# Two tanh-gated cross-attention layers with expert feed-forward stages over 4096 tokens

A Trainium2 kernel in raw Bass, and a series of changes to it. Each change is traced through the code, then its result is given.

The kernel records instructions into one `Line` per engine, and each `put` with a signal returns a mark, the semaphore count reached so far; a later `put` waits on the marks that exist when its Python code runs. In `attention`, 32 items in 8 chunks of 4 pass through `scores`, `shift_rows`, `weights` (three items later), `gate`, `out_part`, `normalise` and `out_project`. `prep_k` and `prep_q` are generators advanced by `step()` once per `r`, four times per item; they split the projections into BF16 parts, store them to DRAM and load them into `kop` and `qop`, rings of `RING` = 3 chunk slots. `free[("qop", c % RING)]` holds the `logit_T` mark of the newest `weights` call on a slot and is what a reload of that slot waits for. Routing, expert and dense feed-forward stages follow, with `fence()` closing each attention layer.

## The inputs

The reference program's inputs, by name, type and shape:

~~~text
x: float32 [32, 128, 128]
ctx_1024: float32 [32, 120, 128]
fside_BxSxS2_0: float32 [32, 128, 120]
mask_BxSxS2_ik1: int32 [32, 128, 120]
mask_1x1xSxS2_bk1: bool [1, 1, 128, 120]
g_xattn: float32 [2]
g_ffn: float32 [2]
L0_xattn_wq_k: float32 [128, 128]
L0_xattn_wq_b: float32 [128]
L0_xattn_wk_k: float32 [128, 128]
L0_xattn_wk_b: float32 [128]
L0_xattn_wv_k: float32 [128, 128]
L0_xattn_wv_b: float32 [128]
L0_xattn_wo_k: float32 [128, 128]
L0_xattn_wo_b: float32 [128]
L0_ffn_Wg: float32 [128, 8]
L0_ffn_W1: float32 [8, 128, 512]
L0_ffn_b1: float32 [8, 512]
L0_ffn_W2: float32 [8, 512, 128]
L0_ffn_b2: float32 [8, 128]
L1_xattn_w_q: float32 [128, 128]
L1_xattn_b_q: float32 [128]
L1_xattn_w_k: float32 [128, 128]
L1_xattn_b_k: float32 [128]
L1_xattn_w_v: float32 [128, 128]
L1_xattn_b_v: float32 [128]
L1_xattn_w_o: float32 [128, 128]
L1_xattn_b_o: float32 [128]
L1_ffn_Wg: float32 [8, 128]
L1_ffn_W1: float32 [8, 512, 128]
L1_ffn_b1: float32 [8, 512]
L1_ffn_Wo: float32 [128, 256]
L1_ffn_bo: float32 [128]
~~~

## The kernel

This version passes the check below. Parts that the changes do not touch are left out, as marked.

~~~python
from contextlib import ExitStack
import concourse.bass as bass
from concourse import mybir
B, S, S2, D = 32, 128, 120, 128
H = 16
DH = D // H
E = 8
HID0 = 512
HID1 = 256
TOPK = 2
TOKENS = B * S
CAP = -(-TOKENS * TOPK * 105 // (E * 100))
SLOTS = E * CAP
CB = 4
NCH = B // CB
CT = CB * S
CK = CB * S2
RING = 3
PAIRS = H // 2
HALF = 64
Q_SLOTS = (0, 1, 2, 0, 1, 0)
K_SLOTS = (0, 0, 0, 1, 1, 2)
SLOT_ROWS = 6 * DH
SHIFT_ROW = SLOT_ROWS
SPARE = HALF - SLOT_ROWS
EPS_LN = 1e-5
EPS_GATE = 1e-9
SCALE = 1.0 / float(DH) ** 0.5
NEG_ADD = -998244352.0
NEG_SET = -float(2 ** 100)
SKIP = float(2 ** 20)
ALU = mybir.AluOpType
ACT = mybir.ActivationFunctionType
# ... lines 34 to 39 left out
AX_X = mybir.AxisListType.X
class Signal:
    def __init__(self, handle):
        self.handle, self.value = handle, 0
class Line:
    def __init__(self):
        self.items = []
    def put(self, emit, after=(), sig=None, by=1):
        self.items.append((emit, tuple(after), sig, by))
        if sig is None:
            return None
        sig.value += by
        return (sig, sig.value)
    def play(self, eng):
        waited = {}
        for emit, after, sig, by in self.items:
            for mark in after:
                if mark is not None and waited.get(id(mark[0]), 0) < mark[1]:
                    eng.wait_ge(mark[0].handle, mark[1])
                    waited[id(mark[0])] = mark[1]
            ins = emit(eng) if emit is not None else None
            if sig is not None:
                ins.then_inc(sig.handle, by)
def flamingo(nc, t, out, scratch):
    top = ExitStack()
    pe, act, dve, pool, sp = Line(), Line(), Line(), Line(), Line()
    signals = {}
    def sig(name):
        if name not in signals:
            signals[name] = Signal(top.enter_context(nc.semaphore(name)))
        return signals[name]
    def sb(stack, name, shape, dt=F32):
        return stack.enter_context(nc.sbuf_tensor(name, shape, dt))
    def load(name, dst, src, after=(), line=None):
        return (line or sp).put(lambda e: e.dma_start(dst, src), after, sig(name), 16)
    def fence():
        marks = [(s, s.value) for s in signals.values() if s.value]
        for line in (pe, act, dve, pool, sp):
            line.put(None, marks)
    x = sb(top, "x_rows", [S, B, D])
# ... lines 80 to 104 left out
    ps = top.enter_context(nc.psum_tensor("psum", [128, 8, 512], F32))
    ps_b = ps.bitcast(BF16) if hasattr(ps, "bitcast") else None
    for name, dst, src in (("ld_w", wq, "wq"), ("ld_w", wk, "wk"), ("ld_w", wv, "wv"), ("ld_w", wo, "wo"),
                           ("ld_w", cols, "cols"), ("ld_w", ident, "ident"), ("ld_w", cbf, "cbf"),
# ... lines 109 to 113 left out
    x_in, ctx_in = [], []
    for c0, c1 in ((0, 1), (1, NCH)):
        for c in range(c0, c1):
            x_in.append(load(f"ld_x{c0}", x[:, c0 * CB:c1 * CB, :], t["x"][:, c0 * CB:c1 * CB, :]) if c == c0 else x_in[-1])
            ctx_in.append(load(f"ld_c{c0}", ctxT[:, c0 * CK:c1 * CK], t["ctxT"][:, c0 * CK:c1 * CK]) if c == c0 else ctx_in[-1])
    act.put(lambda e: e.activation(tg_x[:, :], g_in[:, 0:2], ACT.Tanh), [weights_in], sig("tanh"))
    tanh_done = act.put(lambda e: e.activation(tg_f[:, :], g_in[:, 2:4], ACT.Tanh), (), sig("tanh"))
# ... lines 121 to 128 left out
    MISC = (6, 7)
    def misc_bank():
        k = misc["n"] % 2
        misc["n"] += 1
        return k, ps[:, MISC[k], :]
    ln = {}
    def layernorm(who, slot, c, ready):
# ... lines 136 to 139 left out
            agg = dve.put(lambda e, b=b: e.bn_aggr(m_v[:, b, :], st[:, b, :]), [m, ln.get(("shift", who))], sig("ln_aggr"))
        ln[("agg", who)] = agg
        yield
        ops = [
            lambda e: e.tensor_scalar(r_s[:, 0, :], m_v[:, :, 1], EPS_LN, None, ALU.add),
            lambda e: e.tensor_tensor(r_s[:, 1, :], r_s[:, 0, :], half_c[:, :], ALU.pow),
            lambda e: e.tensor_tensor(r_s[:, 2, :], r_s[:, 1, :], r_s[:, 1, :], ALU.mult),
            lambda e: e.tensor_tensor(r_s[:, 3, :], r_s[:, 2, :], r_s[:, 0, :], ALU.mult),
            lambda e: e.tensor_scalar(r_s[:, 2, :], r_s[:, 3, :], -0.5, 1.5, ALU.mult, ALU.add),
            lambda e: e.tensor_tensor(r_s[:, 4, :], r_s[:, 1, :], r_s[:, 2, :], ALU.mult),
            lambda e: e.tensor_tensor(r_s[:, 5, :], r_s[:, 4, :], m_v[:, :, 0], ALU.mult),
            lambda e: e.tensor_scalar(r_s[:, 5, :], r_s[:, 5, :], -1.0, None, ALU.mult),
        ]
        r = [agg, ln.get(("norm", who)), const_done]
        for op in ops:
            r = [pool.put(op, r, sig("ln_rstd"))]
        ln[("shift", who)] = r[0]
        yield
        for b in range(CB):
            norm = act.put(lambda e, b=b: e.activation(xn[:, slot, b, :], x[:, c * CB + b, :], ACT.Identity,
                                                       bias=r_s[:, 5, b:b + 1], scale=r_s[:, 4, b:b + 1]),
                           r + [ln.get(("rows_free", slot))], sig("ln_norm"))
        ln[("norm", who)] = norm
        yield
        m, bank = misc_bank()
        for b in range(CB):
            tr = pe.put(lambda e, b=b: e.transpose(bank[:, b * S:(b + 1) * S], xn[:, slot, b, :], ident[:, :]),
                        [norm, misc["free"][m], weights_in], sig("ln_T"))
        ln[("rows_free", slot)] = tr
        ln[("T", who)] = misc["free"][m] = act.put(lambda e: e.copy(xnT[:, who, :], bank), [tr, ln.get(("T_free", who))], sig("ln_T_out"))
        yield
    def finish(task):
        for _ in task:
            pass
    def attention(l, bring, after_chunk):
        mem = ExitStack()
        buf = lambda name, shape, dt=F32: sb(mem, f"{name}{l}", shape, dt)
        v_rows = buf("v_rows", [S2, 2, CB, D])
        full = buf("full", [D, 2, CT])
        parts = buf("parts", [D, 2, 3, CT], BF16)
        qop = buf("q_operand", [128, RING, PAIRS, CT], BF16)
        kop = buf("k_operand", [128, RING, PAIRS, 2, CK], BF16)
        neg = buf("neg_rows", [S, 2, CB, S2], BF16)
        negT = buf("neg_cols", [S2, 2, CB, S], BF16)
        shift = buf("shift", [S, 2, H])
        rest = buf("shift_rest", [S, 2, H])
        sparts = buf("shift_parts", [S, 2, 3, H], BF16)
        spT = buf("shift_parts_T", [3 * H, 2, S], BF16)
        expT = buf("exp_T", [S2, 2, H, S])
# ... lines 189 to 192 left out
        if l == 0:
            m_in = buf("mask_in", [S, CB, S2], I32)
            mT_in = buf("maskT_in", [S2, CB, S], I32)
            gT = buf("group_T", [S2, 2, CB, S])
            expG = buf("exp_G", [S2, 2, H, S])
        else:
            m_in = buf("mask_in", [S, S2], U8)
            mT_in = buf("maskT_in", [S2, S], U8)
        q_dram, k_dram, s_dram = scratch["q"], scratch["k"], scratch["shift"]
        n = lambda name: name
        z = []
        for r in range(RING):
            line = (dve, pool)[r % 2]
            z.append(line.put(lambda e, r=r: e.memset(kop[:, r].rearrange("p a b c -> p (a b c)").bitcast(U32), 0), (), sig(n(f"zero{r % 2}_"))))
        ones_in = []
        for r in range(RING):
            for i in range(2):
                m = load(n("ones_row"), kop[HALF * i + SHIFT_ROW:HALF * i + SHIFT_ROW + 3, r, :, i, :],
                         t["ones"][0:3], [z[r]])
        ones_in = m
        a = pool.put(lambda e: e.memset(vx[:], 0.0), (), sig(n("spread0")))
        a = pool.put(lambda e: e.memset(onesx[:], 0.0), (), sig(n("spread0")))
        for g in range(4):
            spread = pool.put(lambda e, g=g: e.memset(onesx[:, g, 8 * g:8 * g + 8], 1.0), [a], sig(n("spread1")))
        free = {}
        q_ready, k_ready, v_ready, neg_ready, g_ready = {}, {}, {}, {}, {}
        def masks(c):
            k = c % 2
            if l == 1:
                if c == 0:
                    a = load(n("mask"), m_in[:], t["mask1"])
                    a = load(n("mask"), mT_in[:], t["mask1T"])
                    pool.put(lambda e: e.tensor_scalar(neg[:, 0, 0, :], m_in[:], NEG_SET, None, ALU.mult), [a], sig(n("neg")))
                    neg_ready[0] = pool.put(lambda e: e.tensor_scalar(negT[:, 0, 0, :], mT_in[:], NEG_SET, None, ALU.mult), (), sig(n("neg")))
                neg_ready[c] = neg_ready[0]
                return
            sl = slice(c * CB, (c + 1) * CB)
            a = load(n("mask"), m_in[:], t["mask0"][:, sl, :], [free.get("m_in")])
            a = load(n("mask"), mT_in[:], t["mask0T"][:, sl, :], [free.get("m_in")])
            g_ready[c] = load(n(f"group{k}_"), gT[:, k], t["groupT"][:, sl, :], [free.get(("g", k))])
            pool.put(lambda e: e.tensor_scalar(neg[:, k], m_in[:], -NEG_ADD, NEG_ADD, ALU.mult, ALU.add),
                     [a, free.get(("neg", k))], sig(n("neg")))
            neg_ready[c] = free["m_in"] = pool.put(
                lambda e: e.tensor_scalar(negT[:, k], mT_in[:], -NEG_ADD, NEG_ADD, ALU.mult, ALU.add),
                [free.get(("negT", k))], sig(n("neg")))
        def split(k, width, made, dram, slots, name):
            f, p = full[:, k, 0:width], parts[:, k, :, 0:width]
            a = act.put(lambda e: e.copy(p[:, 0, :], f), [made, free.get(("parts", k))], sig(n("part0")))
            yield
            a = pool.put(lambda e: e.tensor_tensor(f, f, p[:, 0, :], ALU.subtract), [a], sig(n("left")))
            yield
            a = act.put(lambda e: e.copy(p[:, 1, :], f), [a], sig(n("part1")))
            yield
            a = pool.put(lambda e: e.tensor_tensor(p[:, 2, :], f, p[:, 1, :], ALU.subtract), [a], sig(n("left")))
            free[("full", k)] = a
            yield
            for slot in slots:
                part = Q_SLOTS[slot] if k == 0 else K_SLOTS[slot]
                w = load(n(f"{name}_out"), dram[:, slot], p[:, part, :], [a])
            free[("parts", k)] = live[("split", k)] = w
        def project(c, which, src, src_ready, w, bias_col, scale, width):
            m, bank = misc_bank()
            k = which
            mm = pe.put(lambda e: e.matmul(bank[:, 0:width], w[:, l, :], src, start=True, stop=True),
                        [src_ready, misc["free"][m], weights_in], sig(n("project")))
            made = misc["free"][m] = act.put(
                lambda e: e.activation(full[:, k, 0:width], bank[:, 0:width], ACT.Identity,
                                       bias=cols[:, bias_col:bias_col + 1], scale=scale), [mm, free.get(("full", k)), cols_done], sig(n("projected")))
            return mm, made
        def prep_q(c):
            yield from bring(c)
            yield from layernorm(0, 0, c, x_ready[c])
            mm, made = project(c, 0, xnT[:, 0, :], ln[("T", 0)], wq, 2 * l, SCALE, CT)
            ln[("T_free", 0)] = mm
            for b in range(CB):
                xb = pool.put(lambda e, b=b: e.tensor_tensor(x[:, c * CB + b, :], x[:, c * CB + b, :], bo[:, l, :], ALU.add),
                              [ln[("norm", 0)], bo_done], sig(n("x_bias")))
            x_biased[c] = xb
            yield
            yield from split(0, CT, made, q_dram[c], range(3), "q")
            w = live[("split", 0)]
            r = c % RING
            for i in range(2):
                of_head = q_dram[c].rearrange("(t i) s d n -> i (s d) t n", i=2)[i]
                for s0, s1, src0 in ((0, 3, 0), (3, 5, 0), (5, 6, 0)):
                    load(n(f"q_in{r}_"), qop[HALF * i + s0 * DH:HALF * i + s1 * DH, r, :, :],
                         of_head[src0 * DH:(src0 + s1 - s0) * DH], [w, free.get(("qop", r))])
                q_ready[c] = load(n(f"q_in{r}_"), qop[HALF * i + SLOT_ROWS:HALF * (i + 1), r, :, :], t["zeros"])
        def prep_k(c):
            mm, made = project(c, 1, ctxT[:, c * CK:(c + 1) * CK], ctx_in[c], wk, 2 * l + 1, 1.0, CK)
            yield
            yield from split(1, CK, made, k_dram[c], range(6), "k")
            w = live[("split", 1)]
            r = c % RING
            for i in range(2):
                of_head = k_dram[c].rearrange("(t i) s d n -> i (s d) t n", i=2)[i]
                k_ready[c] = load(n(f"k_in{r}_"), kop[HALF * i:HALF * i + SLOT_ROWS, r, :, i, :], of_head,
                                  [w, free.get(("qop", r)), ones_in, z[r]])
        def prep_v(c):
            m, bank = misc_bank()
            for b in range(CB):
                mm = pe.put(lambda e, b=b: e.matmul(bank[0:S2, b * D:(b + 1) * D], ctxT[:, (c * CB + b) * S2:(c * CB + b + 1) * S2],
                                                    wv[:, l, :], start=True, stop=True),
                            [misc["free"][m], ctx_in[c]], sig(n("v_project")))
            v_ready[c] = misc["free"][m] = dve.put(
                lambda e: e.tensor_tensor(v_rows[:, c % 2], bank[0:S2, :].rearrange("p (b d) -> p b d", b=CB),
                                          bv[0:S2, l:l + 1, :].broadcast_to([S2, CB, D]), ALU.add),
                [mm, free.get(("v", c % 2))], sig(n("v_rows")))
        BANK_S, BANK_T, BANK_AV = 0, 1, 5
        live = {}
        def scores(i, r):
            c, b = divmod(i, CB)
            k = 0 if l == 1 else c % 2
            bb = 0 if l == 1 else b
            bank = ps[:, BANK_S, 0:4 * S2].rearrange("p (h k) -> p h k", h=4)
            pe.put(lambda e: e.matmul(bank, ident_b, neg[:, k, bb:bb + 1, :].broadcast_to([S, 4, S2]), start=True, stop=False),
                   [free.get("S"), neg_ready[c], q_ready[c], k_ready[c]])
            for u in range(2):
                pt = 2 * r + u
                mm = pe.put(lambda e, u=u, pt=pt: e.matmul(bank[:, 2 * u:2 * u + 2, :], qop[:, c % RING, pt, b * S:(b + 1) * S],
                                                           kop[:, c % RING, pt, :, b * S2:(b + 1) * S2], start=False, stop=(u == 1)),
                            (), sig(n("score")) if u == 1 else None)
            mx = free["S"] = dve.put(lambda e: e.tensor_reduce(shift[:, i % 2, 4 * r:4 * r + 4], bank, AX_X, ALU.max, negate=True),
                                     [mm, free.get(("shift", i % 2))], sig(n("row_max")))
            free[("neg", c % 2)] = mm
            if r == 3:
                live[("scored", i)] = mm
                k2 = i % 2
                sp_ = sparts[:, k2]
                order = lambda a: a.rearrange("p (t i) -> p i t", i=2)
                by_part = sp_.rearrange("p s h -> p (s h)").rearrange("p (i s t) -> p i s t", i=2, s=3)
                to = lambda j: by_part[:, :, j, :]
                a = pool.put(lambda e: e.tensor_scalar(to(0), order(shift[:, k2]), 1.0, None, ALU.mult), [mx, free.get(("sparts", k2))], sig(n("shift_part")))
                a = pool.put(lambda e: e.tensor_tensor(order(rest[:, k2]), order(shift[:, k2]), to(0), ALU.subtract), [a], sig(n("shift_part")))
                a = pool.put(lambda e: e.tensor_scalar(to(1), order(rest[:, k2]), 1.0, None, ALU.mult), [a], sig(n("shift_part")))
                a = pool.put(lambda e: e.tensor_tensor(to(2), order(rest[:, k2]), to(1), ALU.subtract), [a], sig(n("shift_part")))
                free[("shift", k2)] = live[("sparts", i)] = a
        def shift_rows(i):
            c, b = divmod(i, CB)
            k2 = i % 2
            m, bank = misc_bank()
            bank_b = bank[0:3 * H, 0:S // 2].bitcast(BF16)
            tr = free[("sparts", k2)] = pe.put(lambda e: e.transpose(bank_b, sparts[:, k2].rearrange("p s h -> p (s h)"), ident_b),
                                               [live[("sparts", i)], misc["free"][m]], sig(n("shift_T")))
            cp = misc["free"][m] = act.put(lambda e: e.copy(spT[:, k2, :], bank_b), [tr, free.get(("spT", k2))], sig(n("shift_T_out")))
            w = free[("spT", k2)] = load(n(f"shift_out{k2}_"), s_dram[i], spT[:, k2, :], [cp])
            for par in range(2):
                src = s_dram[i][par * 3 * PAIRS:(par + 1) * 3 * PAIRS, :].rearrange("(s t) q -> s t q", s=3)
                live[("shift", i)] = load(n(f"shift_in{i % 4}_"), qop[HALF * par + SHIFT_ROW:HALF * par + SHIFT_ROW + 3, c % RING, :, b * S:(b + 1) * S],
                                          src, [w, live[("scored", i)]])
        def weights(i, p):
            c, b = divmod(i, CB)
            k = 0 if l == 1 else c % 2
            bb = 0 if l == 1 else b
            for half in range(2):
                bank = ps[0:S2, BANK_T + 2 * p + half, :]
                pe.put(lambda e, bank=bank: e.matmul(bank.rearrange("p (h q) -> p h q", h=4), ident_b[0:S2, 0:S2],
                                                     negT[:, k, bb:bb + 1, :].broadcast_to([S2, 4, S]), start=True, stop=False),
                       [free.get(("T", p)), live[("shift", i)]])
                for u in range(4):
                    h = 8 * p + 4 * half + u
                    mm = pe.put(lambda e, bank=bank, u=u, h=h: e.matmul(
                        bank[:, u * S:(u + 1) * S], kop[:, c % RING, h // 2, h % 2, b * S2:(b + 1) * S2],
                        qop[:, c % RING, h // 2, b * S:(b + 1) * S], start=False, stop=(u == 3)),
                        (), sig(n("logit_T")) if half == 1 and u == 3 else None)
            free[("negT", c % 2)] = mm
            free[("qop", c % RING)] = mm
            k2 = i % 2
            src = ps[0:S2, BANK_T + 2 * p:BANK_T + 2 * p + 2, :].rearrange("p a (h q) -> p (a h) q", h=4)
            ex = free[("T", p)] = act.put(lambda e: e.activation(expT[:, k2, 8 * p:8 * p + 8, :], src, ACT.Exp),
                                          [mm, free.get(("expT", k2))], sig(n("exp")))
            live[("exp", i, p)] = ex
        def gate(i, p):
            if l == 1:
                return
            c, b = divmod(i, CB)
            k2 = i % 2
            for line, name, h0, h1 in ((dve, "gate_v", 8 * p, 8 * p + 6), (pool, "gate_p", 8 * p + 6, 8 * p + 8)):
                live[(name, i, p)] = line.put(lambda e, h0=h0, h1=h1: e.tensor_tensor(
                    expG[:, k2, h0:h1, :], expT[:, k2, h0:h1, :], gT[:, c % 2, b:b + 1, :].broadcast_to([S2, h1 - h0, S]), ALU.mult),
                    [live[("exp", i, p)], g_ready[c], free.get(("expG", k2))], sig(n(name)))
            if b == CB - 1 and p == 1:
                free[("g", c % 2)] = live[("gate_v", i, 1)]
                free[("g2", c % 2)] = live[("gate_p", i, 1)]
        def spread_v(i):
            c, b = divmod(i, CB)
            dst = vx[:, i % 2, :]
            dst = bass.AP(dst.tensor, dst.offset, [list(dst.ap[0]), [128, 4], [40, 4], [1, DH]])
            a = pool.put(lambda e: e.tensor_scalar(dst, v_rows[:, c % 2, b, :].rearrange("p (j g d) -> p j g d", j=4, g=4), 1.0, None, ALU.mult),
                         [v_ready[c], spread, free.get(("vx", i % 2))], sig(n("spread_v")))
            live[("vx", i)] = a
            free[("v", c % 2)] = a
        def out_part(i, g_lo, g_hi, den):
            k2 = i % 2
            src = expT if den or l == 1 else expG
            for g in range(g_lo, g_hi):
                for j in range(4):
                    h = 4 * j + g
                    lhs = onesx[:, g, :] if den else vx[:, k2, h * 32:(h + 1) * 32]
                    dst = ps[32 * j:32 * j + 32, BANK_AV, (S if den else 0):(2 * S if den else S)]
                    after = [live[("exp", i, 0)], live[("exp", i, 1)], live[("vx", i)], free.get("AV")]
                    if not den and l == 0:
                        after += [live[(nm, i, p)] for nm in ("gate_v", "gate_p") for p in range(2)]
                    mm = pe.put(lambda e, lhs=lhs, dst=dst, h=h, g=g: e.matmul(dst, lhs, src[:, k2, h, :],
                                                                         start=(g == 0 and not den), stop=(g == 3),
                                                                         skip_group_check=True),
                                after, sig(n("av")) if (g == 3 and j == 3) else None)
            if den:
                free[("expT", k2)] = mm
                live[("den", i)] = mm
            else:
                free[("vx", k2)] = mm
                free[("expG", k2)] = mm
        def normalise(i):
            a = dve.put(lambda e: e.reciprocal(rden[:], ps[:, BANK_AV, S:2 * S]), [live[("den", i)], free.get("rden")], sig(n("rden")))
            live[("oT", i)] = free["AV"] = free["rden"] = dve.put(
                lambda e: e.tensor_tensor(oT[:, i % 2, :], ps[:, BANK_AV, 0:S], rden[:], ALU.mult),
                [a, free.get(("oT", i % 2))], sig(n("o_T")))
        def out_project(i):
            c, b = divmod(i, CB)
            m, bank = misc_bank()
            mm = free[("oT", i % 2)] = pe.put(lambda e: e.matmul(bank[:, 0:D], oT[:, i % 2, :], wo[:, l, :], start=True, stop=True),
                                              [live[("oT", i)], misc["free"][m]], sig(n("out_project")))
            misc["free"][m] = dve.put(lambda e: e.scalar_tensor_tensor(x[:, i, :], bank[:, 0:D], tg_x[:, l:l + 1], x[:, i, :],
                                                                       ALU.mult, ALU.add),
                                      [mm, x_biased[c]], sig(n("x_new")))
            if b == CB - 1:
                x_done[c] = misc["free"][m]
        x_biased, x_done = {}, {}
        for task in (prep_k(0), prep_q(0)):
            finish(task)
        masks(0)
        prep_v(0)
        LAG_T, LAG_AV = 3, 4
        preps, after = [], []
        def step():
            for task in list(preps):
                if next(task, "end") == "end":
                    preps.remove(task)
            if after and next(after[0], "end") == "end":
                after.pop(0)
        for i in range(B + LAG_AV + 1):
            c, b = divmod(i, CB)
            if b == 0:
                for task in preps:
                    finish(task)
                preps = [prep_k(c + 1), prep_q(c + 1)] if c + 1 < NCH else []
            if 0 <= i - LAG_AV - 1 < B:
                normalise(i - LAG_AV - 1)
            for r in range(4):
                if i < B:
                    scores(i, r)
                if r % 2 == 0 and 0 <= i - LAG_T < B:
                    weights(i - LAG_T, r // 2)
                if r == 0 and 0 <= i - LAG_AV - 1 < B:
                    out_project(i - LAG_AV - 1)
                if r == 1 and 0 <= i - 1 < B:
                    shift_rows(i - 1)
                if r == 1 and 0 <= i - LAG_AV < B:
                    out_part(i - LAG_AV, 0, 4, False)
                if r == 1 and 0 <= i - LAG_T < B:
                    spread_v(i - LAG_T)
                    gate(i - LAG_T, 0)
                if r == 3 and 0 <= i - LAG_AV < B:
                    out_part(i - LAG_AV, 0, 4, True)
                if r == 3 and 0 <= i - LAG_T < B:
                    gate(i - LAG_T, 1)
                if r == 3 and c + 1 < NCH:
                    if b == 2:
                        if l == 0 and ("g2", (c + 1) % 2) in free:
                            sp.put(None, [free[("g2", (c + 1) % 2)]])
                        masks(c + 1)
                    if b == 3:
                        prep_v(c + 1)
                step()
            j = i - LAG_AV - 1
            if j >= 0 and j % CB == CB - 1:
                after.append(after_chunk(j // CB, x_done[j // CB]))
        for task in after:
            finish(task)
        fence()
        mem.close()
        return x_done
    rt = ExitStack()
    lg = sb(rt, "r_logits", [S, CB, E])
    mx8 = sb(rt, "r_top", [S, CB, E])
    ix8 = sb(rt, "r_index", [S, CB, E], U32)
    ixf = sb(rt, "r_index_f", [S, TOPK, CB])
    oh = sb(rt, "r_onehot", [S, TOPK, CB, E])
    oh_b = sb(rt, "r_onehot_sum", [S, CB, E], BF16)
    run_b = sb(rt, "r_running", [S, E], BF16)
    run_f = sb(rt, "r_running_f", [S, E])
    tot_f = sb(rt, "r_chunk_total", [S, E])
    prod = sb(rt, "r_prod", [S, TOPK, CB, E])
    pos = sb(rt, "r_pos", [S, TOPK, CB])
    keep = sb(rt, "r_keep", [S, TOPK, CB])
    dest = sb(rt, "r_dest", [S, TOPK, CB])
    tmp = sb(rt, "r_tmp", [S, TOPK, CB])
# ... lines 491 to 493 left out
    R = {}
    def zero_slots():
        flat = scratch["xe"].rearrange("n d -> (n d)")
        for at in range(0, SLOTS * D, 128 * 1024):
            k = min(1024, (SLOTS * D - at) // 128)
            R["zero"] = load("zero_slots", flat[at:at + k * 128].rearrange("(p n) -> p n", p=128), t["zero_rows"][:, 0:k])
# ... lines 500 to 518 left out
    def route(c, x_done):
        slot = 1 + c % 2
        yield from layernorm(1, slot, c, x_done)
        yield from choose(0)
        V = lambda fn, after: dve.put(fn, after, sig("r_v"))
        a = V(lambda e: e.tensor_tensor(gate_e[:, 0, :], mx8[:, :, 1], mx8[:, :, 0], ALU.subtract), [R["top"]])
# ... lines 525 to 528 left out
        for b in range(CB):
            srcs = [(tri_b, oh_b[:, b, :])] + [(ones_b, oh_b[:, j, :]) for j in range(b)] + [(ones_b, run_b[:, :])]
            for s_, (lhs, rhs) in enumerate(srcs):
                mm = pe.put(lambda e, lhs=lhs, rhs=rhs, b=b, s_=s_, n_=len(srcs): e.matmul(
                    bank[:, b * E:(b + 1) * E], lhs, rhs, start=(s_ == 0), stop=(s_ == n_ - 1)),
                    [hot, run0, misc["free"][m]] + ([R["run"]] if "run" in R else []), sig("r_mm"))
        for j in range(TOPK):
            a = V(lambda e, j=j: e.tensor_tensor(prod[:, j], oh[:, j], bank[:, 0:CB * E].rearrange("p (b e) -> p b e", b=CB), ALU.mult), [mm, hot])
# ... lines 537 to 545 left out
        yield
        sl = slice(c * CB, (c + 1) * CB)
        V(lambda e: e.tensor_scalar(slot_get[:, :, sl], dest[:], float(SLOTS - 1), None, ALU.min), [a])
        a = V(lambda e: e.tensor_scalar(tmp[:], keep[:], -SKIP, SKIP, ALU.mult, ALU.add), [a])
        R["run"] = V(lambda e: e.tensor_copy(run_b[:], run_f[:]), [t1, mm])
        g = V(lambda e: e.tensor_tensor(gate_e[:, 1, :], gate_e[:, 1, :], gate_e[:, 0, :], ALU.mult), [g])
        put = V(lambda e: e.tensor_tensor(slot_put[:, :, sl], dest[:], tmp[:], ALU.add), [a])
        a = V(lambda e: e.tensor_scalar(tmp[:], keep[:], tg_f[:, 0:1], None, ALU.mult), [put])
        for j in range(TOPK):
            R["w"] = V(lambda e, j=j: e.tensor_tensor(slot_w[:, j, sl], gate_e[:, j, :], tmp[:, j, :], ALU.mult), [a, g])
        R["gate"] = R["lg"] = R["w"]
        yield
# ... lines 558 to 567 left out
    def bring_x(c):
        x_ready[c] = x_in[c]
        if c == 1:
            zero_slots()
        return
        yield
# ... lines 574 to 582 left out
    GW = 3 * 128
# ... lines 584 to 592 left out
    for e_ in range(E):
        if e_ in (0, 1):
            hi = 1 if e_ == 0 else E
            load(f"ld_e{e_}", w1[:, e_:hi], t["w1"][:, e_:hi])
            load(f"ld_e{e_}", w2[:, e_:hi], t["w2"][:, e_:hi])
        w_in[e_] = (sig(f"ld_e{min(e_, 1)}"), 32)
    jobs = [(e_, a, w) for e_ in range(E) for a, w in groups]
    F = {}
    H_BANKS, T_BANKS, Y_BANKS = (0, 1, 2, 3), (4, 5), (6, 7)
    def fetch(n):
        e_, a, w = jobs[n]
        base = e_ * CAP + a
        full_, part_ = divmod(w, 128)
        after = [F.get(("xe", n % 3))] + R["all"]
        if full_:
            F[("in", n)] = load(f"xe_in{n % 3}", xe[:, n % 3, 0:full_, :], scratch["xe"][base:base + full_ * 128, :].rearrange("(s p) d -> p s d", p=128), after)
        if part_:
            F[("in", n)] = load(f"xe_in{n % 3}", xe[0:part_, n % 3, full_, :], scratch["xe"][base + full_ * 128:base + w, :], after)
    def turn(n):
        e_, a, w = jobs[n]
        bank = ps[:, T_BANKS[n % 2], :]
        for s_ in range(-(-w // 128)):
            r_ = min(128, w - 128 * s_)
            mm = pe.put(lambda e, s_=s_, r_=r_: e.transpose(bank[:, s_ * 128:s_ * 128 + r_], xe[0:r_, n % 3, s_, :], ident[0:r_, 0:r_]),
                        [F[("in", n)], F.get(("Tbank", n % 2))], sig("e_T"))
        F[("xe", n % 3)] = mm
        hi = act.put(lambda e: e.copy(xeh[:, n % 2, 0:w], bank[:, 0:w]), [mm, F.get(("xeTfree", n % 2))], sig("e_T_high"))
        F[("xeT", n)] = F[("Tbank", n % 2)] = dve.put(lambda e: e.tensor_tensor(xel[:, n % 2, 0:w], bank[:, 0:w], xeh[:, n % 2, 0:w].bitcast(F32), ALU.subtract),
                                                      [hi], sig("e_T_low"))
    def split_w1(e_):
        a = dve.put(lambda e: e.tensor_copy(w1h[:, e_], w1[:, e_]), [w_in[e_]], sig("e_wh"))
        F[("w1", e_)] = dve.put(lambda e: e.tensor_tensor(w1l[:, e_], w1[:, e_], w1h[:, e_].bitcast(F32), ALU.subtract), [a], sig("e_wl"))
# ... lines 625 to 637 left out
    def down(n):
        e_, a, w = jobs[n]
        bank = ps[:, Y_BANKS[n % 2], :]
        for s_ in range(-(-w // 128)):
            r_ = min(128, w - 128 * s_)
            for q in range(NC0):
                mm = pe.put(lambda e, s_=s_, r_=r_, q=q: e.matmul(bank[0:r_, s_ * D:(s_ + 1) * D], hT[:, n % 2, q, s_ * 128:s_ * 128 + r_], w2[:, e_, q, :],
                                                                  start=(q == 0), stop=(q == NC0 - 1)),
                            [F[("h", n)], F.get(("Y", n % 2))], sig("e_down") if q == NC0 - 1 else None)
        F[("hfree", n % 2)] = mm
        base = e_ * CAP + a
# ... lines 649 to 663 left out
    NJ = len(jobs)
# ... lines 665 to 668 left out
    for n in range(NJ):
        if n % len(groups) == 0 and n // len(groups) + 1 < E:
            split_w1(n // len(groups) + 1)
        if n + 2 < NJ:
# ... lines 673 to 683 left out
    got = sb(feed_mem, "got_rows", [128, 4, TOPK, D])
    xh = sb(feed_mem, "xn_T_high", [D, NCH, CT], F32R)
    xl = sb(feed_mem, "xn_T_low", [D, NCH, CT], F32R)
    vbo = sb(feed_mem, "bo_rows1", [S, D])
    comb = sb(feed_mem, "comb", [S, CB, E])
    cw = sb(feed_mem, "comb_work", [S, 5, CB, E])
    csum = sb(feed_mem, "comb_sum", [S, 4, CB])
    cparts = sb(feed_mem, "comb_parts", [S, CB, 3, E], BF16)
    cT = sb(feed_mem, "comb_T", [3 * E, NCH, CT], BF16)
    vbo_in = load("ld_bo1", vbo[:], t["f1_bo"].partition_broadcast(S))
    tb = dve.put(lambda e: e.tensor_scalar(vbo[:], vbo[:], tg_f[:, 1:2], None, ALU.mult), [vbo_in], sig("f_bo"))
# ... lines 695 to 708 left out
    def add_y(i):
        a = dve.put(lambda e: e.scalar_tensor_tensor(x[:, i, :], got[:, i % 4, 0, :], slot_w[:, 0, i:i + 1], x[:, i, :], ALU.mult, ALU.add), [F[("g", i)]], sig("combine"))
        F[("got", i % 4)] = dve.put(lambda e: e.scalar_tensor_tensor(x[:, i, :], got[:, i % 4, 1, :], slot_w[:, 1, i:i + 1], x[:, i, :], ALU.mult, ALU.add), [a], sig("combine"))
    G = {}
    def weigh(c, x_done):
# ... lines 714 to 716 left out
        V = lambda fn, after: dve.put(fn, after, sig("c_v"))
# ... lines 718 to 765 left out
    def split_weights(e_):
        k = e_ % 2
        a = load(f"ld_v{k}", raw[:, k], t["f1_w1"][:, e_], [vready.get(e_ - 2)])
        a = dve.put(lambda e: e.tensor_copy(vh[:, e_], raw[:, k]), [a], sig("f_wh"))
        vready[e_] = dve.put(lambda e: e.tensor_tensor(vl[:, e_], raw[:, k], vh[:, e_].bitcast(F32), ALU.subtract), [a], sig("f_wl"))
    A_BANKS, B_BANKS, C_BANKS = (0, 1), (2, 3), (4, 5)
    outs = []
    units = [0]
    def up1(bank, c, e_, col, after):
        w = slice(col, col + 128)
        pe.put(lambda e: e.matmul(bank, vh[:, e_, w], xh[:, c, :], start=True, stop=False), after)
        pe.put(lambda e: e.matmul(bank, vh[:, e_, w], xl[:, c, :], start=False, stop=False))
        return pe.put(lambda e: e.matmul(bank, vl[:, e_, w], xh[:, c, :], start=False, stop=True), (), sig("f_up"))
# ... lines 779 to 810 left out
    def down1(c, summed):
        m, bank = misc_bank()
        for b in range(CB):
            for hc in range(2):
                mo = pe.put(lambda e, b=b, hc=hc: e.matmul(bank[:, b * D:(b + 1) * D], acc[:, c % 2, hc, b * S:(b + 1) * S], vo[:, hc, :], start=(hc == 0), stop=(hc == 1)),
                            summed + [misc["free"][m]], sig("f_out"))
        G[("accfree", c % 2)] = mo
        xs = x[:, c * CB:(c + 1) * CB, :]
        fin = misc["free"][m] = dve.put(lambda e: e.scalar_tensor_tensor(xs, bank.rearrange("p (b d) -> p b d", b=CB), tg_f[:, 1:2], xs, ALU.mult, ALU.add),
                                        [mo, G[("x_b", c)]], sig("f_x"))
        outs.append(load("out", out[:, c * CB:(c + 1) * CB, :], xs, [fin]))
# ... lines 822 to 838 left out
def kernel(**inputs):
# ... lines 840 to 853 left out
    arrays = {
# ... lines 855 to 880 left out
        "iota8": c(np.tile(np.arange(E), (128, 1))).astype(f),
# ... lines 882 to 887 left out
    t = {k: nc.dram_tensor(f"in_{k}", v.shape, mb.dt.from_np(v.dtype), kind="ExternalInput").ap() for k, v in arrays.items()}
    out = nc.dram_tensor("out_x", (S, B, D), F32, kind="ExternalOutput").ap()
    scratch = {
        "q": nc.dram_tensor("scratch_q", (NCH, H, 3, DH, CT), BF16, kind="Internal").ap(),
        "k": nc.dram_tensor("scratch_k", (NCH, H, 6, DH, CK), BF16, kind="Internal").ap(),
        "shift": nc.dram_tensor("scratch_shift", (B, 3 * H, S), BF16, kind="Internal").ap(),
        "xe": nc.dram_tensor("scratch_xe", (SLOTS, D), F32, kind="Internal").ap(),
        "y": nc.dram_tensor("scratch_y", (SLOTS, D), F32, kind="Internal").ap(),
# ... lines 896 to 900 left out
~~~

## The check

Each version is built for the chip and then run in the instruction-level simulator with its race detector on. The run must end, and the outputs must be finite and agree with the reference within bounds. A version can fail by a data race (a PSUM bank conflict among them), a semaphore race, a deadlock, NaN or inf, wrong values, a read of memory that it has not written, or a refusal by the build. The simulator fills memory that was never written with NaN and refuses most reads of bytes that still belong to an earlier tile.

## Change 1, to the kernel above

~~~diff
--- before.py
+++ after.py
@@ -229,7 +229,9 @@
             sl = slice(c * CB, (c + 1) * CB)
             a = load(n("mask"), m_in[:], t["mask0"][:, sl, :], [free.get("m_in")])
             a = load(n("mask"), mT_in[:], t["mask0T"][:, sl, :], [free.get("m_in")])
-            g_ready[c] = load(n(f"group{k}_"), gT[:, k], t["groupT"][:, sl, :], [free.get(("g", k))])
+            for _ in range(3):
+                yield
+            g_ready[c] = load(n(f"group{k}_"), gT[:, k], t["groupT"][:, sl, :], [free.get(("g", k)), free.get(("g2", k))])
             pool.put(lambda e: e.tensor_scalar(neg[:, k], m_in[:], -NEG_ADD, NEG_ADD, ALU.mult, ALU.add),
                      [a, free.get(("neg", k))], sig(n("neg")))
             neg_ready[c] = free["m_in"] = pool.put(
@@ -271,6 +273,7 @@
             yield
             yield from split(0, CT, made, q_dram[c], range(3), "q")
             w = live[("split", 0)]
+            yield
             r = c % RING
             for i in range(2):
                 of_head = q_dram[c].rearrange("(t i) s d n -> i (s d) t n", i=2)[i]
@@ -283,6 +286,7 @@
             yield
             yield from split(1, CK, made, k_dram[c], range(6), "k")
             w = live[("split", 1)]
+            yield
             r = c % RING
             for i in range(2):
                 of_head = k_dram[c].rearrange("(t i) s d n -> i (s d) t n", i=2)[i]
@@ -419,12 +423,11 @@
             if b == CB - 1:
                 x_done[c] = misc["free"][m]
         x_biased, x_done = {}, {}
-        for task in (prep_k(0), prep_q(0)):
+        LAG_T, LAG_AV = 3, 4
+        for task in (prep_k(0), prep_q(0), masks(0)):
             finish(task)
-        masks(0)
         prep_v(0)
-        LAG_T, LAG_AV = 3, 4
-        preps, after = [], []
+        preps, after = [prep_k(1), prep_q(1)], []
         def step():
             for task in list(preps):
                 if next(task, "end") == "end":
@@ -436,7 +439,9 @@
             if b == 0:
                 for task in preps:
                     finish(task)
-                preps = [prep_k(c + 1), prep_q(c + 1)] if c + 1 < NCH else []
+                preps = [prep_k(c + 2), prep_q(c + 2)] if c + 2 < NCH else []
+            if b == 2 and c + 1 < NCH:
+                preps.append(masks(c + 1))
             if 0 <= i - LAG_AV - 1 < B:
                 normalise(i - LAG_AV - 1)
             for r in range(4):
@@ -457,13 +462,8 @@
                     out_part(i - LAG_AV, 0, 4, True)
                 if r == 3 and 0 <= i - LAG_T < B:
                     gate(i - LAG_T, 1)
-                if r == 3 and c + 1 < NCH:
-                    if b == 2:
-                        if l == 0 and ("g2", (c + 1) % 2) in free:
-                            sp.put(None, [free[("g2", (c + 1) % 2)]])
-                        masks(c + 1)
-                    if b == 3:
-                        prep_v(c + 1)
+                if r == 3 and b == 3 and c + 1 < NCH:
+                    prep_v(c + 1)
                 step()
             j = i - LAG_AV - 1
             if j >= 0 and j % CB == CB - 1:
~~~

The change starts `prep_k` and `prep_q` two chunks ahead instead of one, adds one `yield` before their ring loads, and makes `masks` a stepped generator whose `gT` load also waits on `g2`. Two things are to be checked: whether the `qop` loads in `prep_q` wait for the slot's last `weights` matmul, and whether the `kop` loads in `prep_k` wait for that matmul too.

Take chunk 3, whose tasks now start at loop index 4 and advance once per `r`. It reuses ring slot 0 of chunk 0, whose last read is `weights(3, 1)`, emitted at index 6, `r == 2`, just before the eleventh step. `prep_q` meets no yield in `bring_x`, four printed ones in `layernorm`, one after `x_bias`, four in `split` and the new one. Its `qop` loads fall in step eleven and take the eighth `logit_T` increment as their mark. TensorE completes matmuls in program order (the Trainium skill, "TensorE: Matmul & The Clock Gate"), so this place holds.

`prep_k` meets one yield after `project`, four in `split` and the new one. Its `kop` loads fall in step seven: index 5, `r == 2`. The newest mark there belongs to `weights(2, 1)`: two increments for each of items 0, 1 and 2, so `logit_T` at 6.

Both `weights(3, 0)` and `weights(3, 1)` still read `kop` slot 0. The other waits, `w`, `ones_in` and `z[r]`, name earlier puts, which cannot depend on those reads. The DMA overwrites the slot unordered with them.

Verdict: it fails with a data race.

Result: the version failed with a data race.

~~~text
RaceCondition: Single-core race (core 0)
WRITE(k_operand0) without proper synchronization with prior op READ(k_operand0) which is PE instruction #239, but this WRITE is only synchronized with PE instructions through #215. The current op is SDMA packets on HWDGE queue of SP (qSPDynamicHW) engines 0,1,2,3,4,5,6,7,8,9,10,11,12,13,14,15 (#115 on engine 0).
Prior Instruction I-370 :  PE Matmult out=[dt.float32@psum_set+512:[[4096, 120], [1, 128]]] in=[dt.bfloat16@q_operand0_set+384:[[12288, 128], [1, 128]], dt.bfloat16@k_operand0_set+360:[[23040, 128], [1, 120]]] start_tensor_calc=False stop_tensor_calc=False tile_size=(128, 128) tile_position=(0, 0) 
[cut]
~~~

## Change 2, to the kernel above

~~~diff
--- before.py
+++ after.py
@@ -229,7 +229,9 @@
             sl = slice(c * CB, (c + 1) * CB)
             a = load(n("mask"), m_in[:], t["mask0"][:, sl, :], [free.get("m_in")])
             a = load(n("mask"), mT_in[:], t["mask0T"][:, sl, :], [free.get("m_in")])
-            g_ready[c] = load(n(f"group{k}_"), gT[:, k], t["groupT"][:, sl, :], [free.get(("g", k))])
+            for _ in range(3):
+                yield
+            g_ready[c] = load(n(f"group{k}_"), gT[:, k], t["groupT"][:, sl, :], [free.get(("g", k)), free.get(("g2", k))])
             pool.put(lambda e: e.tensor_scalar(neg[:, k], m_in[:], -NEG_ADD, NEG_ADD, ALU.mult, ALU.add),
                      [a, free.get(("neg", k))], sig(n("neg")))
             neg_ready[c] = free["m_in"] = pool.put(
@@ -250,6 +252,10 @@
                 part = Q_SLOTS[slot] if k == 0 else K_SLOTS[slot]
                 w = load(n(f"{name}_out"), dram[:, slot], p[:, part, :], [a])
             free[("parts", k)] = live[("split", k)] = w
+        def ring_free(c):
+            yield
+            while c >= RING and ("exp", (c - RING + 1) * CB - 1, 1) not in live:
+                yield
         def project(c, which, src, src_ready, w, bias_col, scale, width):
             m, bank = misc_bank()
             k = which
@@ -283,6 +289,7 @@
             yield
             yield from split(1, CK, made, k_dram[c], range(6), "k")
             w = live[("split", 1)]
+            yield from ring_free(c)
             r = c % RING
             for i in range(2):
                 of_head = k_dram[c].rearrange("(t i) s d n -> i (s d) t n", i=2)[i]
@@ -419,12 +426,11 @@
             if b == CB - 1:
                 x_done[c] = misc["free"][m]
         x_biased, x_done = {}, {}
-        for task in (prep_k(0), prep_q(0)):
+        LAG_T, LAG_AV = 3, 4
+        for task in (prep_k(0), prep_q(0), masks(0)):
             finish(task)
-        masks(0)
         prep_v(0)
-        LAG_T, LAG_AV = 3, 4
-        preps, after = [], []
+        preps, after = [prep_k(1), prep_q(1)], []
         def step():
             for task in list(preps):
                 if next(task, "end") == "end":
@@ -436,7 +442,9 @@
             if b == 0:
                 for task in preps:
                     finish(task)
-                preps = [prep_k(c + 1), prep_q(c + 1)] if c + 1 < NCH else []
+                preps = [prep_k(c + 2), prep_q(c + 2)] if c + 2 < NCH else []
+            if b == 2 and c + 1 < NCH:
+                preps.append(masks(c + 1))
             if 0 <= i - LAG_AV - 1 < B:
                 normalise(i - LAG_AV - 1)
             for r in range(4):
@@ -457,13 +465,8 @@
                     out_part(i - LAG_AV, 0, 4, True)
                 if r == 3 and 0 <= i - LAG_T < B:
                     gate(i - LAG_T, 1)
-                if r == 3 and c + 1 < NCH:
-                    if b == 2:
-                        if l == 0 and ("g2", (c + 1) % 2) in free:
-                            sp.put(None, [free[("g2", (c + 1) % 2)]])
-                        masks(c + 1)
-                    if b == 3:
-                        prep_v(c + 1)
+                if r == 3 and b == 3 and c + 1 < NCH:
+                    prep_v(c + 1)
                 step()
             j = i - LAG_AV - 1
             if j >= 0 and j % CB == CB - 1:
~~~

The change starts `prep_k` and `prep_q` two chunks ahead, turns `masks` into a stepped generator, and adds `ring_free`, which `prep_k` steps through before its `kop` loads. Two things are to be checked: whether the key tested in `ring_free` names the last `weights` call reading the `kop` slot, and whether the `qop` loads in `prep_q` are emitted after that call.

For chunk 3, `ring_free` tests `("exp", (c - RING + 1) * CB - 1, 1)`, which is ("exp", 3, 1). Slot 0 last held chunk 0, items 0 to 3, and `weights(3, 1)` is the final call to read it. That call sets `free[("qop", c % RING)]` before it stores the key in `live`, so the `kop` loads take `logit_T` at 8. The first place holds.

`prep_q` does not step through `ring_free`. For the same chunk it starts at loop index 4, one step per `r`. `bring_x` returns before its yield; `layernorm` has four printed yields, then there is one after `x_bias` and four in `split`. The tenth step emits the `q_out` stores and goes straight on to the `qop` loads. Step ten is index 6, `r == 1`.

At that point `weights(3, 0)` has been emitted at `r == 0`, giving `logit_T` 7, while `weights(3, 1)` follows at `r == 2`. That call reads pairs 4 to 7 of `qop` slot 0, and the loads write all 8 pairs. Their only other wait, `w`, covers the earlier stores. The write and those reads are unordered, a data race.

Verdict: it fails with a data race.

Result: the version failed with a data race.

~~~text
RaceCondition: Single-core race (core 0)
WRITE(q_operand0) without proper synchronization with prior op READ(q_operand0) which is PE instruction #274, but this WRITE is only synchronized with PE instructions through #252. The current op is SDMA packets on HWDGE queue of SP (qSPDynamicHW) engines 0,1,2,3,4,5,6,7,8,9,10,11 (#123 on engine 0).
Prior Instruction I-417 :  PE Matmult out=[dt.float32@psum_set+1664:[[4096, 120], [1, 128]]] in=[dt.bfloat16@q_operand0_set+2432:[[12288, 128], [1, 128]], dt.bfloat16@k_operand0_set+4680:[[23040, 128], [1, 120]]] start_tensor_calc=False stop_tensor_calc=False tile_size=(128, 128) tile_position=(0, 0) 
[cut]
~~~

## Change 3, to the kernel above

~~~diff
--- before.py
+++ after.py
@@ -161,6 +161,7 @@
                            r + [ln.get(("rows_free", slot))], sig("ln_norm"))
         ln[("norm", who)] = norm
         yield
+        yield
         m, bank = misc_bank()
         for b in range(CB):
             tr = pe.put(lambda e, b=b: e.transpose(bank[:, b * S:(b + 1) * S], xn[:, slot, b, :], ident[:, :]),
@@ -229,7 +230,9 @@
             sl = slice(c * CB, (c + 1) * CB)
             a = load(n("mask"), m_in[:], t["mask0"][:, sl, :], [free.get("m_in")])
             a = load(n("mask"), mT_in[:], t["mask0T"][:, sl, :], [free.get("m_in")])
-            g_ready[c] = load(n(f"group{k}_"), gT[:, k], t["groupT"][:, sl, :], [free.get(("g", k))])
+            for _ in range(3):
+                yield
+            g_ready[c] = load(n(f"group{k}_"), gT[:, k], t["groupT"][:, sl, :], [free.get(("g", k)), free.get(("g2", k))])
             pool.put(lambda e: e.tensor_scalar(neg[:, k], m_in[:], -NEG_ADD, NEG_ADD, ALU.mult, ALU.add),
                      [a, free.get(("neg", k))], sig(n("neg")))
             neg_ready[c] = free["m_in"] = pool.put(
@@ -250,6 +253,10 @@
                 part = Q_SLOTS[slot] if k == 0 else K_SLOTS[slot]
                 w = load(n(f"{name}_out"), dram[:, slot], p[:, part, :], [a])
             free[("parts", k)] = live[("split", k)] = w
+        def ring_free(c):
+            yield
+            while c >= RING and ("exp", (c - RING + 1) * CB - 1, 1) not in live:
+                yield
         def project(c, which, src, src_ready, w, bias_col, scale, width):
             m, bank = misc_bank()
             k = which
@@ -271,6 +278,7 @@
             yield
             yield from split(0, CT, made, q_dram[c], range(3), "q")
             w = live[("split", 0)]
+            yield from ring_free(c)
             r = c % RING
             for i in range(2):
                 of_head = q_dram[c].rearrange("(t i) s d n -> i (s d) t n", i=2)[i]
@@ -283,6 +291,7 @@
             yield
             yield from split(1, CK, made, k_dram[c], range(6), "k")
             w = live[("split", 1)]
+            yield from ring_free(c)
             r = c % RING
             for i in range(2):
                 of_head = k_dram[c].rearrange("(t i) s d n -> i (s d) t n", i=2)[i]
@@ -419,12 +428,11 @@
             if b == CB - 1:
                 x_done[c] = misc["free"][m]
         x_biased, x_done = {}, {}
-        for task in (prep_k(0), prep_q(0)):
+        LAG_T, LAG_AV = 3, 4
+        for task in (prep_k(0), prep_q(0), masks(0)):
             finish(task)
-        masks(0)
         prep_v(0)
-        LAG_T, LAG_AV = 3, 4
-        preps, after = [], []
+        preps, after = [prep_k(1), prep_q(1)], []
         def step():
             for task in list(preps):
                 if next(task, "end") == "end":
@@ -436,7 +444,9 @@
             if b == 0:
                 for task in preps:
                     finish(task)
-                preps = [prep_k(c + 1), prep_q(c + 1)] if c + 1 < NCH else []
+                preps = [prep_k(c + 2), prep_q(c + 2)] if c + 2 < NCH else []
+            if b == 2 and c + 1 < NCH:
+                preps.append(masks(c + 1))
             if 0 <= i - LAG_AV - 1 < B:
                 normalise(i - LAG_AV - 1)
             for r in range(4):
@@ -444,7 +454,7 @@
                     scores(i, r)
                 if r % 2 == 0 and 0 <= i - LAG_T < B:
                     weights(i - LAG_T, r // 2)
-                if r == 0 and 0 <= i - LAG_AV - 1 < B:
+                if r == 1 and 0 <= i - LAG_AV - 1 < B:
                     out_project(i - LAG_AV - 1)
                 if r == 1 and 0 <= i - 1 < B:
                     shift_rows(i - 1)
@@ -457,13 +467,8 @@
                     out_part(i - LAG_AV, 0, 4, True)
                 if r == 3 and 0 <= i - LAG_T < B:
                     gate(i - LAG_T, 1)
-                if r == 3 and c + 1 < NCH:
-                    if b == 2:
-                        if l == 0 and ("g2", (c + 1) % 2) in free:
-                            sp.put(None, [free[("g2", (c + 1) % 2)]])
-                        masks(c + 1)
-                    if b == 3:
-                        prep_v(c + 1)
+                if r == 3 and b == 3 and c + 1 < NCH:
+                    prep_v(c + 1)
                 step()
             j = i - LAG_AV - 1
             if j >= 0 and j % CB == CB - 1:
~~~

The change starts `prep_k` and `prep_q` two chunks ahead, puts `ring_free` before both ring loads, makes `masks` a stepped generator, adds a `yield` in `layernorm`, and moves `out_project` to `r == 1`. Two things are to be checked: whether `ring_free` holds the `qop` and `kop` loads until the slot's last `weights` call is emitted, and whether the `gT` load follows both engines' last `gate` reads.

Chunk c + 2 takes the ring slot of chunk c - 1, whose last item is 4c - 1. With c + 2 as argument, `(c - RING + 1) * CB - 1` gives 4c - 1, and `weights(4c - 1, 1)` stores that `exp` key after setting `free[("qop", c % RING)]`. It is emitted at index 4c + 2, `r == 2`. `prep_k` spins in `ring_free` until then and `prep_q` cannot leave it sooner, so both ring loads carry the slot's final `logit_T` mark, 8 for chunk 3. The `finish` at index 4c + 4 finds the key present and cannot loop for ever. `q_ready` and `k_ready` are first needed at index 4c + 8.

`masks(c + 1)` joins `preps` at index 4c + 2 and yields three times, so its `gT` load is in the step at `r == 3`. `gate(4c - 1, 1)` precedes that step and sets both `("g", k)` and `("g2", k)`; VectorE and GpSimd each run their queue in order.

In `layernorm` the new yield precedes `misc_bank()`. `out_project` at `r == 1` still follows `normalise` and waits for `live[("oT", i)]`. Every mark names an earlier put, so no wait circle forms.

Verdict: it passes the check.

Result: the version passed the check.
